# A change to a kernel

A Trainium2 kernel in Tile for eight cores. Each change is traced through the code before it is run; then its result is given, and at the end why.

## The inputs

From the reference program:

~~~python
kernel_name = 'mk_decoder_preln_d1_seqx_r4_195fe3'
~~~

The reference program's inputs, by name, type and shape, before any split over the cores:

~~~text
x: bfloat16 [16, 128, 1024]
ctx_4096: bfloat16 [16, 128, 1024]
L0_attn_Wq: bfloat16 [1024, 1024]
L0_attn_Wk: bfloat16 [1024, 256]
L0_attn_Wv: bfloat16 [1024, 256]
L0_attn_Wo: bfloat16 [1024, 1024]
L0_ffn_W_res: bfloat16 [16, 1024]
L0_ffn_W_pre: bfloat16 [4, 1024]
L0_ffn_W_post: bfloat16 [4, 1024]
L0_ffn_H_res_base: bfloat16 [4, 4]
L0_ffn_H_pre_base: bfloat16 [4]
L0_ffn_H_post_base: bfloat16 [4]
L0_ffn_gate: bfloat16 [1]
L0_ffn_W_branch: bfloat16 [256, 256]
~~~

## The kernel

This version passes the check below.

~~~python
import numpy as np
import ml_dtypes
from concourse import mybir
from concourse import replica_groups as rg
F32 = mybir.dt.float32
BF = mybir.dt.bfloat16
ALU = mybir.AluOpType
AF = mybir.ActivationFunctionType
X = mybir.AxisListType.X
NEG = -1.0e9
CORES = [list(range(8))]
SPLIT = 40
def input_shard_spec():
    s = (("core_a", "core_b", "hbm"), None, None)
    return {"x": s, "ctx_4096": s}
def _consts():
    n = 128
    t = np.arange(n)
    I = np.eye(n)
    def fwd(freqs, even):
        m = np.zeros((n, n))
        ang = 2 * np.pi * np.outer(t, freqs) / n
        m[:, :64] = np.cos(ang)
        m[:, 64:] = -np.sin(ang)
        if even:
            m[:, 64] = (-1.0) ** t
        return m
    fe = np.arange(64)
    fo = np.arange(64) + 0.5
    Fe, Fo = fwd(fe, True), fwd(fo, False)
    def inv(freqs, even, conj_first, scale):
        g1 = np.zeros((n, n))
        g2 = np.zeros((n, n))
        ang = 2 * np.pi * np.outer(freqs, t) / n
        c, s = np.cos(ang) * 2 / n, np.sin(ang) * 2 / n
        g1[:64], g1[64:] = c, c
        sgn = 1.0 if conj_first else -1.0
        g2[:64], g2[64:] = sgn * s, -sgn * s
        if even:
            g1[0] = 1.0 / n
            g1[64] = (-1.0) ** t / n
            g2[0] = 0
            g2[64] = 0
        return g1 * scale, g2 * scale
    G1, G2 = inv(fe, True, True, 1.0)
    Ge1, Ge2 = inv(fe, True, False, 0.5)
    Go1, Go2 = inv(fo, False, False, 0.5)
    D = I.copy()
    D[127, :] -= 1.0
    sel = np.zeros((n, n))
    sel[127, :] = 1.0
    invf = 1.0 / (500000.0 ** (np.arange(0, 32, 2) / 32.0))
    ang = np.outer(t, invf)
    cos = np.concatenate([np.cos(ang)] * 2, axis=1)
    sin = np.concatenate([-np.sin(ang), np.sin(ang)], axis=1)
    mN = np.where(t[None, :] > t[:, None], NEG, 0.0)
    def rep4(m):
        c = np.zeros((n, 4, n))
        for rho in range(4):
            for a in range(4):
                c[32 * rho : 32 * rho + 32, a] = m[32 * a : 32 * a + 32]
        return c.reshape(n, 4 * n)
    first = dict(ident=I, cos=cos, sin=sin)
    second = dict(mC=rep4(mN), mCT=rep4(mN.T), DFe=D @ Fe, DFo=D @ Fo, Fe=Fe, Fo=Fo, G1=G1, G2=G2, Ge1=Ge1, Ge2=Ge2, Go1=Go1, Go2=Go2, sel=sel)
    return first, second
def kernel(tc, ins, outs):
    nc = tc.nc
    V, S, T, G = nc.vector, nc.scalar, nc.tensor, nc.gpsimd
    out = outs[0]
    first, second = _consts()
    pools = []
    def bfarr(d):
        return np.concatenate([d[k] for k in d], axis=1).astype(ml_dtypes.bfloat16)
    import contextlib
    with contextlib.ExitStack() as es:
        cp = es.enter_context(tc.sbuf_pool(name="cp", bufs=1))
        wk = es.enter_context(tc.sbuf_pool(name="wk", bufs=2))
        w8 = es.enter_context(tc.sbuf_pool(name="w8", bufs=8))
        w4 = es.enter_context(tc.sbuf_pool(name="w4", bufs=4))
        big = es.enter_context(tc.sbuf_pool(name="big", bufs=1))
        wqp = es.enter_context(tc.sbuf_pool(name="wqp", bufs=2))
        psB = es.enter_context(tc.psum_pool(name="psB", bufs=1))
        NB = 8
        slots = [0.0] * NB
        sid = {}
        now = [0.0]
        def pb(dt=F32):
            w = 512 if dt == F32 else 1024
            k = min((s, i) for i, s in enumerate(slots) if s is not None)[1]
            t = psB.tile([128, w], dt, name="pb", tag="pb%d" % k)
            sid[id(t)] = (k, t)
            slots[k] = None
            return t
        def rel(t):
            slots[sid.pop(id(t))[0]] = now[0]
        def mm(o, l, r, start, stop, **kw):
            T.matmul(o, l, r, start=start, stop=stop, skip_group_check=True, **kw)
        S.preload_act_table_set("natural_log_exp_and_others")
        eps = cp.tile([128, 2], F32, name="eps")
        V.memset(eps[:, 0:1], 1e-5)
        V.memset(eps[:, 1:2], 1e-5 * 1.1920929e-07)
        wz = cp.tile([128, 512], BF, name="wz")
        V.memset(wz[:], 1.0)
        x = cp.tile([128, 2, 1024], BF, name="x")
        for b in range(2):
            nc.sync.dma_start(x[:, b], ins["x"][b])
        cst1 = cp.tile([128, sum(v.shape[1] for v in first.values())], BF, name="cst1")
        c1 = nc.inline_tensor(bfarr(first), name="cst_first")
        G.dma_start(cst1[:], c1[:, :])
        cst2 = cp.tile([128, sum(v.shape[1] for v in second.values())], BF, name="cst2")
        c2 = nc.inline_tensor(bfarr(second), name="cst_second")
        C = {}
        for tl, dd in ((cst1, first), (cst2, second)):
            o = 0
            for k, v in dd.items():
                C[k] = tl[:, o : o + v.shape[1]]
                o += v.shape[1]
        ident = C["ident"]
        wkv = cp.tile([128, 8, 512], BF, name="wkv")
        nc.sync.dma_start(wkv[:, :, 0:256], ins["L0_attn_Wk"][:, :].rearrange("(a p) n -> p a n", p=128))
        nc.sync.dma_start(wkv[:, :, 256:512], ins["L0_attn_Wv"][:, :].rearrange("(a p) n -> p a n", p=128))
        wqv = ins["L0_attn_Wq"][:, :].rearrange("(a p) n -> p a n", p=128)
        wqs = [wqp.tile([128, 8, 512], BF, name="wq") for h in range(2)]
        for h in range(2):
            for a in range(2):
                nc.sync.dma_start(wqs[h][:, 4 * a : 4 * a + 4], wqv[:, 4 * a : 4 * a + 4, 512 * h : 512 * h + 512])
        nc.sync.dma_start(cst2[:], c2[:, :])
        ctx = cp.tile([128, 2, 1024], BF, name="ctx")
        for b in range(2):
            nc.sync.dma_start(ctx[:, b], ins["ctx_4096"][b])
        wo = big.tile([128, 8, 1024], BF, name="wo", offset=0)
        wov = ins["L0_attn_Wo"][:, :].rearrange("(a p) n -> p a n", p=128)
        for a in range(2):
            nc.sync.dma_start(wo[:, 4 * a : 4 * a + 4], wov[:, 4 * a : 4 * a + 4])
        wb = cp.tile([128, 2, 256], BF, name="wb")
        nc.sync.dma_start(wb[:], ins["L0_ffn_W_branch"][:, :].rearrange("(a p) n -> p a n", p=128))
        wc = cp.tile([24, 1024], BF, name="wc")
        nc.sync.dma_start(wc[0:16], ins["L0_ffn_W_res"][:, :])
        nc.sync.dma_start(wc[16:20], ins["L0_ffn_W_pre"][:, :])
        nc.sync.dma_start(wc[20:24], ins["L0_ffn_W_post"][:, :])
        base = cp.tile([128, 25], BF, name="base")
        nc.sync.dma_start(base[:, 0:16], ins["L0_ffn_H_res_base"][:, :].flatten().partition_broadcast(128))
        nc.sync.dma_start(base[:, 16:20], ins["L0_ffn_H_pre_base"][:].partition_broadcast(128))
        nc.sync.dma_start(base[:, 20:24], ins["L0_ffn_H_post_base"][:].partition_broadcast(128))
        nc.sync.dma_start(base[:, 24:25], ins["L0_ffn_gate"][:].partition_broadcast(128))
        vO = cp.tile([128, 2, 8, 40], BF, name="vO")
        G.memset(vO[:], 1.0)
        warm = pb()
        for _ in range(12):
            mm(warm[:], wz[:, 0:128], wz[:], True, True)
        rel(warm)
        def ln_fin_t(st, tag):
            yield "V", 81, 130
            mv = wk.tile([128, 2], F32, name="mv" + tag)
            V.bn_aggr(mv[:], st[:])
            yield "S", 188, 130
            lv = wk.tile([128, 1], F32, name="lv" + tag)
            S.activation(lv[:], mv[:, 1:2], AF.Ln, bias=eps[:, 0:1])
            yield "S", 94, 150
            rs = wk.tile([128, 1], F32, name="rs" + tag)
            S.activation(rs[:], lv[:], AF.Exp, scale=-0.5)
            yield "V", 70, 130
            nmr = wk.tile([128, 1], F32, name="nmr" + tag)
            V.scalar_tensor_tensor(nmr[:], mv[:, 0:1], -1.0, rs[:], ALU.mult, ALU.mult)
            return mv, rs, nmr
        xT = cp.tile([128, 8, 2, 128], BF, name="xT")
        def ln1(b):
            st = wk.tile([128, 2, 6], F32, name="st")
            for h in range(2):
                V.bn_stats(st[:, h], x[:, b, 512 * h : 512 * h + 512])
                yield
            mv, rs, nmr = yield from ln_fin_t(st, "1")
            yield
            xh = wk.tile([128, 1024], BF, name="xh", tag="xh")
            V.tensor_scalar(xh[:], x[:, b], rs[:], nmr[:], ALU.mult, ALU.add)
            yield xh
        lns = [ln1(0), ln1(1)]
        xhs = []
        for b, n in ((0, 6), (1, 1), (0, 2), (1, 7)):
            for _ in range(n):
                r = next(lns[b])
                if r is not None and not isinstance(r, tuple):
                    xhs.append(r)
        for b in range(2):
            xh = xhs[b]
            pt = pb(BF)
            for k in range(8):
                T.transpose(pt[:, 128 * k : 128 * k + 128], xh[:, 128 * k : 128 * k + 128], ident)
            p3 = pt[:].rearrange("p (k t) -> p k t", k=8)
            S.copy(xT[:, 0:4, b], p3[:, 0:4])
            V.tensor_copy(xT[:, 4:8, b], p3[:, 4:8])
            rel(pt)
        qT = cp.tile([128, 8, 256], BF, name="qT")
        kT = cp.tile([128, 2, 256], BF, name="kT")
        def rope(q, n):
            t = w4.tile([128, 2, 512], BF, name="rt", tag="ta")
            w = 16 * n
            h3 = lambda ap: ap.rearrange("p (h d) -> p h d", d=32)
            q3, t1, t2 = h3(q), h3(t[:, 0, 0 : 32 * n]), h3(t[:, 1, 0 : 32 * n])
            cb = C["cos"].unsqueeze(1).to_broadcast([128, n, 32])
            sb = C["sin"].unsqueeze(1).to_broadcast([128, n, 32])
            yield "V", (66 + w) / 0.96, 0
            V.tensor_tensor(t1, q3, cb, op=ALU.mult)
            yield "V", (66 + w / 2) / 0.96, 0
            V.tensor_tensor(t2[:, :, 0:16], q3[:, :, 16:32], sb[:, :, 0:16], op=ALU.mult)
            yield "V", (66 + w / 2) / 0.96, 200
            V.tensor_tensor(t2[:, :, 16:32], q3[:, :, 0:16], sb[:, :, 16:32], op=ALU.mult)
            return t
        def proj(b, w):
            for h in range(2):
                yield "P", 1052, 0, 1 - h
                if h == 0:
                    p = pb()
                for a in range(4 * h, 4 * h + 4):
                    mm(p[:], xT[:, a, b], w[:, a], a == 0, a == 7)
            return p
        def t_kv(b):
            bs = slice(128 * b, 128 * b + 128)
            p = yield from proj(b, wkv)
            yield "S", 265, 150
            kn = w4.tile([128, 512], BF, name="kn", tag="tq")
            S.copy(kn[:, 0:256], p[:, 0:256])
            yield "S", 265, 0
            S.copy(vO[:, b, :, 0:32], p[:, 256:512].rearrange("p (g d) -> p g d", g=8))
            rel(p)
            t = yield from rope(kn[:, 0:256], 8)
            yield "P", 270, 0, 1
            pr = pb()
            for h in range(2):
                for i in range(2):
                    mm(pr[:, 128 * h : 128 * h + 128], t[:, i, 128 * h : 128 * h + 128], ident, i == 0, i == 1)
            yield "S", 265, 200
            S.copy(kT[:, :, bs], pr[:, 0:256].rearrange("p (h t) -> p h t", h=2))
            rel(pr)
        def t_q(b, hf):
            bs = slice(128 * b, 128 * b + 128)
            p = yield from proj(b, wqs[hf])
            yield "S", 480, 150
            qn = w4.tile([128, 512], BF, name="qn", tag="tq")
            S.copy(qn[:].rearrange("p (j r d) -> p j r d", j=4, r=4), p[:].rearrange("p (r j d) -> p j r d", j=4, r=4))
            rel(p)
            t = yield from rope(qn[:], 16)
            yield "P", 540, 0, 1
            pr = pb()
            for j in range(4):
                for i in range(2):
                    mm(pr[:, 128 * j : 128 * j + 128], t[:, i, 128 * j : 128 * j + 128], ident, i == 0, i == 1)
            yield "S", 480, 200
            S.copy(qT[:, 4 * hf : 4 * hf + 4, bs], pr[:].rearrange("p (j t) -> p j t", j=4))
            rel(pr)
        wcT = cp.tile([128, 8, 24], BF, name="wcT")
        g1 = cp.tile([128, 4], F32, name="g1")
        csum = cp.tile([128, 24], F32, name="csum")
        gi = cp.tile([128, 16], F32, name="gi")
        omg = cp.tile([128, 1], F32, name="omg")
        def t_wc():
            yield "P", 300, 0, 1
            pw = pb(BF)
            for k in range(8):
                T.transpose(pw[:, 24 * k : 24 * k + 24], wc[0:24, 128 * k : 128 * k + 128], ident[0:24, 0:24])
            yield "S", 210, 150
            S.copy(wcT[:], pw[:, 0:192].rearrange("p (k n) -> p k n", k=8))
            rel(pw)
            yield "P", 200, 0, 1
            ps = pb()
            for k in range(8):
                mm(ps[:, 0:24], wz[:, 0:128], wcT[:, k], k == 0, k == 7)
            yield "S", 80, 150
            S.copy(csum[:], ps[:, 0:24])
            rel(ps)
            yield "V", 70, 130
            G.memset(gi[:], 0.0)
            V.tensor_scalar(g1[:, 0:1], base[:, 24:25], -80.0, None, ALU.max)
            yield "S", 94, 150
            S.activation(g1[:, 1:2], g1[:, 0:1], AF.Exp, scale=-1.0)
            yield "V", 70, 130
            V.tensor_scalar(g1[:, 2:3], g1[:, 1:2], 1.0, None, ALU.add)
            yield "V", 75, 130
            V.reciprocal(g1[:, 3:4], g1[:, 2:3])
            yield "V", 70, 130
            V.tensor_scalar(omg[:], g1[:, 3:4], -1.0, 1.0, ALU.mult, ALU.add)
            yield "V", 70, 130
            V.tensor_copy(gi[:, 0:16:5], omg[:].to_broadcast([128, 4]))
        SC = 1.0 / np.sqrt(32.0)
        x1s, Hs = {}, {}
        nms = []
        for k in range(2):
            nm = cp.tile([128, 4, 4, 32], BF, name="negm%d" % k)
            G.memset(nm[:], 0.0)
            nms.append(nm)
        cxT = {b: wk.tile([128, 8, 128], BF, name="ctxT") for b in range(2)}
        def t_att(b, hf):
            bs = slice(128 * b, 128 * b + 128)
            ctxT = cxT[b]
            cx = w4.tile([128, 512], BF, name="cx", tag="tc")
            negm = nms[hf]
            PTs, pcs, pt = {}, {}, []
            def red(r):
                V.tensor_reduce(negm[:].rearrange("p b r c -> p (b r c)")[:, 32 * r : 32 * r + 388 : 129], pn[r][:].rearrange("p (j k) -> p j k", j=4), axis=X, op=ALU.max, negate=True)
                rel(pn[r])
            def ex(r):
                if r % 2 == 0:
                    PTs[r // 2] = w4.tile([128, 1024], BF, name="PT")
                S.activation(PTs[r // 2][:, 512 * (r % 2) : 512 * (r % 2) + 512], pt[r][:], AF.Exp, scale=SC)
                rel(pt[r])
            def av(rp):
                yield "P", 460, 0, 1
                pcs[rp] = pb()
                for ri in range(2):
                    r = 2 * rp + ri
                    for j in range(4):
                        o = 33 * (4 * ri + j)
                        c = 512 * ri + 128 * j
                        mm(pcs[rp][:, o : o + 33], PTs[rp][:, c : c + 128], vO[:, b, 4 * hf + r, 0:33], True, True)
                pc3 = pcs[rp][:, 0:264].rearrange("p (e d) -> p e d", e=8)
                yield "V", 120, 130
                r8 = w4.tile([128, 8], F32, name="r8")
                V.reciprocal(r8[:], pc3[:, :, 32])
                c0 = 256 * rp
                yield "V", 335, 200
                V.tensor_tensor(cx[:, c0 : c0 + 256].rearrange("p (e d) -> p e d", e=8), pc3[:, :, 0:32], r8[:].unsqueeze(2).to_broadcast([128, 8, 32]), op=ALU.mult)
                rel(pcs[rp])
            yield "P", 750, 0, 4
            pn = [pb() for r in range(4)]
            for a in range(4):
                for r in range(4):
                    rs = slice(32 * r, 32 * r + 32)
                    mm(pn[r][32 * a : 32 * a + 32].rearrange("p (j k) -> p j k", j=4), ident[rs, rs], C["mC"][rs, 128 * a : 128 * a + 128].unsqueeze(1).to_broadcast([32, 4, 128]), True, False, tile_position=(32 * r, 32 * a))
            for j in range(4):
                for r in range(4):
                    rs = slice(32 * r, 32 * r + 32)
                    mm(pn[r][:, 128 * j : 128 * j + 128], qT[rs, 4 * hf + j, bs], kT[rs, hf, bs], False, j == 3, tile_position=(32 * r, 0))
            yield "mark", "nat%d%d" % (b, hf)
            for r in range(4):
                yield "V", 598, 200 if r == 3 else 0
                red(r)
            yield "P", 270, 0, 1
            tn = pb()
            for j in range(4):
                mm(tn[:, 128 * j : 128 * j + 128], negm[:, j].rearrange("p r c -> p (r c)"), ident, True, True)
            yield "S", 480, -400
            nT = w4.tile([128, 512], BF, name="nT", tag="te")
            S.copy(nT[:], tn[:])
            now[0] += 400
            rel(tn)
            yield "P", 800, 0, 4
            for r in range(4):
                pt.append(pb())
            for a in range(4):
                for r in range(4):
                    rs = slice(32 * r, 32 * r + 32)
                    mm(pt[r][32 * a : 32 * a + 32].rearrange("p (j q) -> p j q", j=4), ident[rs, rs], C["mCT"][rs, 128 * a : 128 * a + 128].unsqueeze(1).to_broadcast([32, 4, 128]), True, False, tile_position=(32 * r, 32 * a))
            for r in range(4):
                rs = slice(32 * r, 32 * r + 32)
                mm(pt[r][:].rearrange("p (j q) -> p j q", j=4), kT[rs, hf, bs], qT[rs, 4 * hf : 4 * hf + 4, bs], False, False, tile_position=(32 * r, 0))
            yield "P", 300, 0
            for r in range(4):
                rs = slice(32 * r, 32 * r + 32)
                mm(pt[r][:], wz[rs, 0:128], nT[rs], False, True, tile_position=(32 * r, 0))
            yield "S", 480, 0
            ex(0)
            yield "S", 480, 0
            ex(1)
            yield "join", "/kv%d" % b
            yield "spawn", "a", av(0), 200
            yield "S", 480, 0
            ex(2)
            yield "S", 480, 0
            ex(3)
            yield "spawn", "b", av(1), 200
            yield "join", "a"
            yield "join", "b"
            yield "P", 240, 0, 1
            tp = pb(BF)
            for k in range(4):
                T.transpose(tp[:, 128 * k : 128 * k + 128], cx[:, 128 * k : 128 * k + 128], ident)
            yield "S", 480, 200
            S.copy(ctxT[:, 4 * hf : 4 * hf + 4].rearrange("p a q -> p (a q)"), tp[:, 0:512])
            rel(tp)
        def t_wo(b):
            ctxT = cxT[b]
            x1 = wk.tile([128, 1024], BF, name="x1")
            st = wk.tile([128, 2, 6], F32, name="st")
            for h in range(2):
                sl = slice(512 * h, 512 * h + 512)
                for half in range(2):
                    yield "P", 1060 + 260 * (1 - half), 0, 1 - half
                    if half == 0:
                        px = pb()
                        mm(px[:], ident, x[:, b, sl], True, False)
                    for m in range(4 * half, 4 * half + 4):
                        mm(px[:], ctxT[:, m], wo[:, m, sl], False, m == 7)
                yield "S", 480, 150
                S.copy(x1[:, sl], px[:])
                rel(px)
                yield "V", 602, 130
                V.bn_stats(st[:, h], x1[:, sl])
            mv, rs, nmr = yield from ln_fin_t(st, "2")
            yield "V", 320, 200
            x2h = wk.tile([128, 1024], BF, name="x2h")
            V.tensor_scalar(x2h[:], x1[:], rs[:], nmr[:], ALU.mult, ALU.add)
            x1s[b] = (x1, x2h)
        Vs = {}
        Vsp = [cp.tile([128, 2, 2, 1024], BF, name="Vsp%d" % b) for b in range(2)]
        for b in range(2):
            for h in range(2):
                for i, nm in enumerate(("Fe", "Fo")):
                    Vs[nm, b, h] = Vsp[b][:, i, 0, 512 * h : 512 * h + 512]
                    Vs[nm + "2", b, h] = Vsp[b][:, i, :, 512 * h : 512 * h + 512]
        def t_ctx(b):
            for h in range(2):
                for nm in ("Fe", "Fo"):
                    yield "P", 263, 0, 1
                    p = pb()
                    mm(p[:], C["D" + nm], ctx[:, b, 512 * h : 512 * h + 512], True, True)
                    yield "S", 480, 0
                    S.copy(Vs[nm, b, h], p[:])
                    rel(p)
            yield "D", 0, 3200
            nc.sync.dma_start(Vsp[b][0:64, :, 1], Vsp[b][64:128, :, 0])
            nc.sync.dma_start(Vsp[b][64:128, :, 1], Vsp[b][0:64, :, 0])
        def t_xat(b, h):
            x1, x2h = x1s[b]
            sl = slice(512 * h, 512 * h + 512)
            yield "P", 263, 0, 1
            p = pb()
            mm(p[:], C["Fe"], x2h[:, sl], True, True)
            yield "S", 480, 150
            qf = w4.tile([128, 512], BF, name="qf", tag="tq")
            S.copy(qf[:], p[:])
            rel(p)
            yield "V", 602, 200
            A = w4.tile([128, 2, 512], BF, name="A", tag="ta")
            V.tensor_tensor(A[:], qf[:].unsqueeze(1).to_broadcast([128, 2, 512]), Vs["Fe2", b, h], op=ALU.mult)
            yield "P", 600, 0, 1
            p = pb()
            for c in range(4):
                cs = slice(128 * c, 128 * c + 128)
                mm(p[:, cs], A[:, 0, cs], C["G1"], True, False)
                mm(p[:, cs], A[:, 1, cs], C["G2"], False, True)
            yield "S", 480, 150
            co = w4.tile([128, 4, 128], F32, name="co")
            S.copy(co[:].rearrange("p c l -> p (c l)"), p[:])
            rel(p)
            T9 = w4.tile([128, 4, 9], F32, name="T9")
            R = w4.tile([128, 4, 128], F32, name="R")
            for c in range(4):
                yield "V", 205, 0
                V.max(T9[:, c, 0:8], co[:, c])
            for c in range(4):
                yield "V", 205, 130 if c == 3 else 0
                V.match_replace(R[:, c], T9[:, c, 0:8], co[:, c], -3.0e38)
            yield "V", 602, 130
            V.tensor_reduce(T9[:, :, 8], R[:], axis=X, op=ALU.max)
            d9 = w4.tile([128, 4, 9], F32, name="d9")
            yield "V", 110, 130
            V.tensor_tensor(d9[:], T9[:], T9[:, :, 0:1].to_broadcast([128, 4, 9]), op=ALU.subtract)
            M = w4.tile([128, 4, 128], BF, name="M", tag="tm")
            E = w4.tile([128, 4, 128], BF, name="E", tag="te")
            def mask():
                yield "V", 602, 130
                V.tensor_tensor(M[:], co[:], T9[:, :, 8:9].to_broadcast([128, 4, 128]), op=ALU.is_ge)
            yield "spawn", "m", mask(), 300
            yield "S", 125, 150
            e9 = w4.tile([128, 4, 9], F32, name="e9")
            S.activation(e9[:], d9[:], AF.Exp)
            yield "V", 106, 150
            s9 = w4.tile([128, 4], F32, name="s9")
            V.tensor_reduce(s9[:], e9[:], axis=X, op=ALU.add)
            yield "S", 97, 150
            l9 = w4.tile([128, 4], F32, name="l9")
            S.activation(l9[:], s9[:], AF.Ln)
            yield "V", 73, 150
            nb = w4.tile([128, 4], F32, name="nb")
            V.scalar_tensor_tensor(nb[:], T9[:, :, 0], -1.0, l9[:], ALU.mult, ALU.subtract)
            for c in range(4):
                yield "S", 293, 150 if c == 3 else 0
                S.activation(E[:, c], co[:, c], AF.Exp, bias=nb[:, c : c + 1])
            yield "join", "m"
            yield "V", 335, 200
            W = w4.tile([128, 4, 128], BF, name="W", tag="tw")
            V.tensor_tensor(W[:], E[:], M[:], op=ALU.mult)
            yield "P", 240, 0, 1
            pt = pb(BF)
            for c in range(4):
                T.transpose(pt[:, 128 * c : 128 * c + 128], W[:, c], ident)
            yield "S", 480, 200
            WT = w4.tile([128, 512], BF, name="WT", tag="tc")
            S.copy(WT[:], pt[:, 0:512])
            rel(pt)
            yield "P", 530, 0, 2
            ps = []
            for f in ("e", "o"):
                p = pb()
                mm(p[:], C["F" + f], WT[:], True, True)
                ps.append(p)
            prs = {}
            def prod(fi, f):
                yield "S", 480, 150
                wf = w4.tile([128, 512], BF, name="wf", tag="tq")
                S.copy(wf[:], ps[fi][:])
                rel(ps[fi])
                yield "V", 602, 200
                prs[f] = w4.tile([128, 2, 512], BF, name="pr", tag="ta")
                V.tensor_tensor(prs[f][:], wf[:].unsqueeze(1).to_broadcast([128, 2, 512]), Vs["F" + f + "2", b, h], op=ALU.mult)
            yield "spawn", "e", prod(0, "e"), 0
            yield "spawn", "o", prod(1, "o"), 0
            yield "join", "e"
            yield "P", 1050, 0, 1
            px = pb()
            mm(px[:], C["sel"], ctx[:, b, sl], True, False)
            mm(px[:], ident, x1[:, sl], False, False)
            for i in (1, 2):
                mm(px[:], C["Ge%d" % i], prs["e"][:, i - 1], False, False)
            yield "join", "o"
            yield "P", 530, 0
            for i in (1, 2):
                mm(px[:], C["Go%d" % i], prs["o"][:, i - 1], False, i == 2)
            if (b, "x2") not in Hs:
                Hs[b, "x2"] = wk.tile([128, 1024], BF, name="x2", tag="xh")
                Hs[b, "st"] = wk.tile([128, 2, 6], F32, name="st")
            yield "S", 480, 150
            S.copy(Hs[b, "x2"][:, sl], px[:])
            rel(px)
            if (b, "x2T") not in Hs:
                Hs[b, "x2T"] = wk.tile([128, 1024], BF, name="x2T", bufs=2)
            x2T = Hs[b, "x2T"]
            def tr():
                yield "P", 240, 0, 1
                pt = pb(BF)
                for k in range(4):
                    T.transpose(pt[:, 128 * k : 128 * k + 128], Hs[b, "x2"][:, 512 * h + 128 * k : 512 * h + 128 * k + 128], ident)
                yield "S", 480, 200
                S.copy(x2T[:, sl], pt[:, 0:512])
                rel(pt)
            yield "spawn", "t", tr(), 0
            yield "V", 602, 130
            V.bn_stats(Hs[b, "st"][:, h], Hs[b, "x2"][:, sl])
            yield "join", "t"
        def t_ffa(b):
            x2 = Hs[b, "x2"]
            x2T = Hs[b, "x2T"]
            kk = wk.tile([128, 2, 4, 4], F32, name="kk")
            G.memset(kk[:], 0.0)
            mv = wk.tile([128, 2], F32, name="mv3")
            yield "V", 81, 130
            V.bn_aggr(mv[:], Hs[b, "st"][:])
            al = wk.tile([128, 4], F32, name="al")
            yield "S", 188, 130
            S.activation(al[:, 0:1], mv[:, 1:2], AF.Ln, bias=eps[:, 1:2], scale=1.0 + 1.1920929e-07)
            yield "S", 94, 150
            S.activation(al[:, 1:2], al[:, 0:1], AF.Exp, scale=-0.5)
            yield "P", 300, 0, 1
            pl = pb()
            for k in range(8):
                mm(pl[:, 0:24], x2T[:, 128 * k : 128 * k + 128], wcT[:, k], k == 0, k == 7)
            yield "V", 70, 130
            V.scalar_tensor_tensor(al[:, 2:3], mv[:, 0:1], -1.0, al[:, 1:2], ALU.mult, ALU.mult)
            L0 = wk.tile([128, 24], F32, name="L0")
            yield "V", 90, 130
            V.scalar_tensor_tensor(L0[:], csum[:], al[:, 2:3], base[:, 0:24], ALU.mult, ALU.add)
            L = wk.tile([128, 24], F32, name="L")
            yield "V", 90, 130
            V.scalar_tensor_tensor(L[:], pl[:, 0:24], al[:, 1:2], L0[:], ALU.mult, ALU.add)
            rel(pl)
            Hs[b, "L"] = (L, mv)
            yield "mark", "L%d" % b
            L4 = L[:, 0:16].rearrange("p (i j) -> p i j", i=4)
            rm = wk.tile([128, 4], F32, name="rm")
            yield "V", 85, 130
            V.tensor_reduce(rm[:], L4, axis=X, op=ALU.max)
            Z1 = wk.tile([128, 4, 4], F32, name="Z1")
            yield "V", 85, 130
            V.tensor_tensor(Z1[:], L4, rm[:].unsqueeze(2).to_broadcast([128, 4, 4]), op=ALU.subtract)
            cm = wk.tile([128, 4], F32, name="cm")
            yield "V", 85, 130
            V.tensor_reduce(cm[:], Z1[:].rearrange("p i j -> p j i"), axis=X, op=ALU.max)
            W = wk.tile([128, 4, 4], F32, name="Wz")
            yield "V", 85, 130
            V.scalar_tensor_tensor(W[:], cm[:].unsqueeze(1).to_broadcast([128, 4, 4]), -3.7, Z1[:], ALU.add, ALU.max)
            WT = W[:].rearrange("p i j -> p j i")
            dd = wk.tile([128, 2, 4, 3], F32, name="dd")
            yield "V", 85, 0
            V.tensor_tensor(dd[:, 0], W[:, :, 0:3], W[:, :, 1:4], op=ALU.subtract)
            yield "V", 85, 130
            V.tensor_tensor(dd[:, 1], WT[:, :, 0:3], WT[:, :, 1:4], op=ALU.subtract)
            vr = wk.tile([128, 4, 4], F32, name="vr")
            yield "S", 107, -107
            S.activation(vr[:], W[:, 3].unsqueeze(1).to_broadcast([128, 4, 4]), AF.Exp, scale=10.0)
            de = wk.tile([128, 2, 4, 3], F32, name="de")
            yield "V", 91, 130
            V.tensor_tensor(de[:], dd[:], dd[:, :, 3:4].to_broadcast([128, 2, 4, 3]), op=ALU.subtract)
            yield "S", 113, 150
            S.activation(kk[:, :, :, 1:4], de[:], AF.Exp, scale=10.0)
            Hs[b] = dict(W=W, kr=kk[:, 0], kc=kk[:, 1], vr=vr)
        def t_pp(b):
            x2 = Hs[b, "x2"]
            L, mv = Hs[b, "L"]
            lv = wk.tile([128, 1], F32, name="lv3")
            yield "S", 188, 130
            S.activation(lv[:], mv[:, 1:2], AF.Ln, bias=eps[:, 0:1])
            rs = wk.tile([128, 1], F32, name="rs3")
            yield "S", 94, 150
            S.activation(rs[:], lv[:], AF.Exp, scale=-0.5)
            nmr = wk.tile([128, 1], F32, name="nmr3")
            yield "V", 70, 130
            V.scalar_tensor_tensor(nmr[:], mv[:, 0:1], -1.0, rs[:], ALU.mult, ALU.mult)
            x3 = wk.tile([128, 1024], BF, name="x3")
            for h in range(2):
                yield "S", 670, 200
                S.activation(x3[:, 512 * h : 512 * h + 512], x2[:, 512 * h : 512 * h + 512], AF.Identity, scale=rs[:], bias=nmr[:])
            L2 = L[:, 16:24].rearrange("p (i j) -> p i j", i=2)
            rm = wk.tile([128, 2], F32, name="rm2")
            yield "V", 80, 130
            V.tensor_reduce(rm[:], L2, axis=X, op=ALU.max)
            Z = wk.tile([128, 2, 4], F32, name="Z2")
            yield "V", 80, 130
            V.tensor_tensor(Z[:], L2, rm[:].unsqueeze(2).to_broadcast([128, 2, 4]), op=ALU.subtract)
            E = wk.tile([128, 2, 4], F32, name="E2")
            yield "S", 100, 150
            S.activation(E[:], Z[:], AF.Exp)
            r1 = wk.tile([128, 2], F32, name="r1")
            yield "V", 80, 130
            V.tensor_reduce(r1[:], E[:], axis=X, op=ALU.add)
            r2 = wk.tile([128, 2], F32, name="r2")
            yield "V", 85, 130
            V.reciprocal(r2[:], r1[:])
            hpp = wk.tile([128, 8], F32, name="hpp")
            yield "V", 80, 130
            V.tensor_tensor(hpp[:].rearrange("p (i j) -> p i j", i=2), E[:], r2[:].unsqueeze(2).to_broadcast([128, 2, 4]), op=ALU.mult)
            W = Hs[b]["W"]
            A = wk.tile([128, 4, 4], F32, name="A1")
            yield "V", 85, 130
            V.tensor_tensor(A[:], W[:], W[:, 3:4].to_broadcast([128, 4, 4]), op=ALU.subtract)
            B = wk.tile([128, 4, 4], F32, name="B1")
            yield "V", 85, 130
            V.tensor_tensor(B[:], A[:], A[:, :, 3:4].to_broadcast([128, 4, 4]), op=ALU.subtract)
            Pe = wk.tile([128, 4, 4], F32, name="Pe")
            yield "S", 107, 150
            S.activation(Pe[:], B[:], AF.Exp, scale=10.0)
            Pg = wk.tile([128, 4, 4], F32, name="Pg")
            yield "V", 85, 130
            V.tensor_scalar(Pg[:], Pe[:], g1[:, 3:4], None, ALU.mult)
            dpre = wk.tile([128, 4, 128], BF, name="dpre")
            dpost = wk.tile([128, 4, 128], BF, name="dpost")
            for n in range(4):
                yield "S", 293, 200
                S.activation(dpre[:, n], ident, AF.Copy, scale=hpp[:, n : n + 1])
            yield "P", 460, 0, 1
            pp = pb()
            for c in range(2):
                for n in range(4):
                    mm(pp[:, 128 * c : 128 * c + 128], x3[:, 256 * n + 128 * c : 256 * n + 128 * c + 128], dpre[:, n], n == 0, n == 3)
            for n in range(4):
                yield "S", 293, 200
                S.activation(dpost[:, n], ident, AF.Copy, scale=hpp[:, 4 + n : 5 + n])
            xp = wk.tile([128, 256], BF, name="xp")
            yield "S", 265, 200
            S.copy(xp[:], pp[:, 0:256])
            rel(pp)
            yield "P", 260, 0, 1
            py = pb()
            for c in range(2):
                mm(py[:, 0:256], xp[:, 128 * c : 128 * c + 128], wb[:, c], c == 0, c == 1)
            y = wk.tile([128, 256], BF, name="y")
            yield "S", 265, 200
            S.copy(y[:], py[:, 0:256])
            rel(py)
            Hs[b].update(x2=x2, x3=x3, y=y, dpost=dpost, Pg=Pg)
        def t_sink(b):
            kr, kc, v = Hs[b]["kr"], Hs[b]["kc"], Hs[b]["vr"]
            fl = "p i j -> p (i j)"
            def recip(d, s, it):
                sb = s[:, :, 3].unsqueeze(1).to_broadcast([128, 4, 4])
                if b == 0 and it >= SPLIT:
                    yield "V", 119, 0
                    V.reciprocal(d[:, 0:2], sb[:, 0:2])
                    yield "V", 119, 127
                    V.reciprocal(d[:, 2:4], sb[:, 2:4])
                else:
                    yield "V", 169, 127
                    V.reciprocal(d[:], sb)
            for it in range(50):
                s1 = wk.tile([128, 4, 4], F32, name="s1")
                yield "V", 82, 127
                V.tensor_tensor_scan(s1[:].rearrange(fl), kr.rearrange(fl), v[:].rearrange(fl), initial=0.0, op0=ALU.mult, op1=ALU.add)
                ur = wk.tile([128, 4, 4], F32, name="ur")
                yield from recip(ur, s1, it)
                s2 = wk.tile([128, 4, 4], F32, name="s2")
                yield "V", 82, 127
                V.tensor_tensor_scan(s2[:].rearrange(fl), kc.rearrange(fl), ur[:].rearrange(fl), initial=0.0, op0=ALU.mult, op1=ALU.add)
                if it == 49:
                    T1 = wk.tile([128, 4, 4], F32, name="T1")
                    yield "V", 85, 0
                    V.tensor_tensor(T1[:], Hs[b]["Pg"][:], ur[:, 0].unsqueeze(2).to_broadcast([128, 4, 4]), op=ALU.mult)
                v = wk.tile([128, 4, 4], F32, name="vn")
                yield from recip(v, s2, it)
                if b == 1 and it >= 44:
                    yield "spawn", "w%d" % it, warmup(v, it), 0
            H2 = wk.tile([128, 4, 4], F32, name="H2")
            yield "V", 85, 130
            V.tensor_tensor(H2[:], T1[:], v[:], op=ALU.mult)
            H3 = wk.tile([128, 16], F32, name="H3")
            yield "V", 85, 130
            V.tensor_tensor(H3[:], H2[:].rearrange("p i j -> p (i j)"), gi[:], op=ALU.add)
            Hs[b]["H3"] = H3
        wps = []
        def warmup(v, it):
            wu = wk.tile([128, 16], BF, name="wu")
            yield "S", 107, 150
            S.copy(wu[:], v[:].rearrange("p i j -> p (i j)"))
            yield "P", 860, 0, 0 if wps else 1
            if not wps:
                wps.append(pb())
            for _ in range(4):
                mm(wps[0][0:16, :], wu[:], wz[:], True, True)
            if it == 49:
                rel(wps[0])
        mine = {(b, i): cp.tile([128, 256], BF, name="mine%d%d" % (b, i)) for b in range(2) for i in range(4)}
        def t_base(b):
            x2, y, dpost = (Hs[b][k] for k in ("x2", "y", "dpost"))
            yield "P", 860, 0, 4
            Hs[b]["pos"] = [pb() for i in range(4)]
            for i in range(4):
                po = Hs[b]["pos"][i]
                mm(po[:, 0:256], ident, x2[:, 256 * i : 256 * i + 256], True, False)
                mm(po[:, 0:256], dpost[:, i], y[:], False, False)
        def t_ffb(b):
            x3, H3, pos = (Hs[b][k] for k in ("x3", "H3", "pos"))
            dgs = [w4.tile([128, 4, 128], BF, name="dg", tag="tm") for i in range(4)]
            def mix(i, ev, t):
                yield "P", 430, 0
                for j in range(4):
                    mm(pos[i][:, 0:256], dgs[i][:, j], x3[:, 256 * j : 256 * j + 256], False, j == 3)
                yield ev, t, 0
                (S.copy if ev == "S" else V.tensor_copy)(mine[b, i][:], pos[i][:, 0:256])
                rel(pos[i])
            def dga(i):
                for j in range(4):
                    yield "S", 293, 130 * (j == 3)
                    S.activation(dgs[i][:, j], ident, AF.Copy, scale=H3[:, 4 * i + j : 4 * i + j + 1])
                yield "spawn", "m", mix(i, "S", 265), 0
                yield "join", "m"
            yield "spawn", "a", dga(3), 0
            for i in range(3):
                for j in range(4):
                    yield "V", 105, 0
                    V.tensor_scalar(dgs[i][:, j], ident, H3[:, 4 * i + j : 4 * i + j + 1], None, ALU.mult)
                yield "spawn", "m%d" % i, mix(i, "SSV"[i], 265 if i < 2 else 331), 200
            for k in ("m0", "m1", "m2", "a"):
                yield "join", k
        every = big.tile([128, 8, 2, 1024], BF, name="every", offset=0)
        orr = out[:, :, :].rearrange("(r b) p n -> b p r n", b=2)
        ccs = []
        def t_send(b):
            yield "G", 100, 0
            if b == 0:
                ccs.append(es.enter_context(tc.collective(replica_groups=CORES, shared_outs=[every[:]], sems=6)))
            cc = ccs[0]
            for arm in tc.SwitchCoreId([mybir.EngineType.Pool, mybir.EngineType.SP], n=128):
                rank = arm.logical % 8
                dst = rg.logical_to_physical_core_id(arm.logical - rank, arm.node_id_4)
                peer = rg.CoreAddress.from_physical(dst)
                mask = rg.get_dma_mask_from_physical(arm.pa.phys, dst)
                n = sum(bin(rg.get_dma_mask_from_physical(rg.logical_to_physical_core_id(arm.logical - rank + r, arm.node_id_4), dst)).count("1") for r in range(8))
                for i in range(4):
                    sl = slice(256 * i, 256 * i + 256)
                    sem = cc.sems[i // 2] if b == 0 else cc.sems[2 + i]
                    cc.remote_dma(every[:, rank, b, sl], mine[b, i][:], remote_sem=sem, pid=peer.pnc, routing_id=peer.rid, dma_engine_mask=mask)
                    if rank == 0 and (b == 1 or i % 2 == 1):
                        if b == 0:
                            sl = slice(256 * i - 256, 256 * i + 256)
                        cc.wait_inc(sem, n * (2 - b), acquire=[every[:, :, b, sl]])
                        nc.sync.dma_start(orr[b][:, :, sl], every[:, :, b, sl])
        tasks, active, done = {}, [], {}
        free = {}
        seq = [0]
        def task(name, fn, args=(), deps=(), at=0, prio=50):
            tasks[name] = (fn, args, list(deps), at, prio)
        def start(name, gen, ready, prio):
            seq[0] += 1
            t = [ready, prio, seq[0], name, gen, None]
            active.append(t)
            advance(t)
        def jn(t, r):
            return r[1][1:] if r[1][0] == "/" else t[3] + "/" + r[1]
        def advance(t):
            r = next(t[4], None)
            while r is not None and r[0] in ("spawn", "join", "mark"):
                if r[0] == "spawn":
                    start(t[3] + "/" + r[1], r[2], t[0] + r[3], t[1])
                elif r[0] == "mark":
                    done[r[1]] = t[0]
                else:
                    k = jn(t, r)
                    if k not in done:
                        break
                    t[0] = max(t[0], done[k])
                r = next(t[4], None)
            t[5] = r
            if r is None:
                active.remove(t)
                done[t[3]] = t[0]
        task("wc", t_wc, at=28000, prio=40)
        for b in range(2):
            p = 20 * b
            task("kv%d" % b, t_kv, (b,), at=6800 + 2200 * b, prio=p)
            for hf in range(2):
                task("q%d%d" % (b, hf), t_q, (b, hf), at=9900 + 3200 * hf, prio=p + 1 + 2 * hf)
                task("att%d%d" % (b, hf), t_att, (b, hf), ["kv%d" % b, "q%d%d" % (b, hf)], 14000, p + 2 + 2 * hf)
            task("ctx%d" % b, t_ctx, (b,), at=16000 + 2000 * b, prio=p + 5)
            task("wo%d" % b, t_wo, (b,), ["att%d0" % b, "att%d1" % b], prio=p + 6)
            for h in range(2):
                task("xat%d%d" % (b, h), t_xat, (b, h), ["wo%d" % b, "ctx%d" % b], prio=p + 7 + h)
            task("ffa%d" % b, t_ffa, (b,), ["xat%d0" % b, "xat%d1" % b, "wc"], prio=p + 9)
            task("pp%d" % b, t_pp, (b,), ["ffa%d" % b], prio=80)
            task("base%d" % b, t_base, (b,), ["pp%d" % b, "sink0"] if b else ["pp0"], prio=81)
            task("sink%d" % b, t_sink, (b,), ["ffa%d" % b], prio=75 - 5 * b)
            task("ffb%d" % b, t_ffb, (b,), ["sink%d" % b, "base%d" % b], prio=60 + b)
            task("send%d" % b, t_send, (b,), ["ffb%d" % b], prio=90)
        log = []
        SLACK = 0
        while tasks or active:
            for name in list(tasks):
                fn, args, deps, at, prio = tasks[name]
                if all(d in done for d in deps):
                    del tasks[name]
                    start(name, fn(*args), max([at] + [done[d] for d in deps]), prio)
            cand, weak, again = [], [], False
            held = []
            for t in sorted(active, key=lambda t: (t[1], t[2])):
                r = t[5]
                if r[0] == "join":
                    if jn(t, r) in done:
                        t[0] = max(t[0], done[jn(t, r)])
                        advance(t)
                        again = True
                        break
                    continue
                st = max(t[0], free.get(r[0], 0))
                if len(r) > 3 and r[3]:
                    fs = sorted(s for s in slots if s is not None)
                    k = r[3] + sum(n for rt, n in held if rt <= st)
                    st0 = max(st, fs[r[3] - 1] if len(fs) >= r[3] else 1e18)
                    st = max(st, fs[k - 1] if len(fs) >= k else 1e18)
                    held.append((t[0], r[3]))
                    if st0 < 1e18:
                        weak.append((st0, t[1], t[2], t))
                if st < 1e18:
                    cand.append((st, t[1], t[2], t))
            if again:
                continue
            cand = cand or weak
            s1 = next((c[0] for c in cand if c[3][3] == "sink1"), None)
            if s1 is not None:
                cand = [c for c in cand if c[3][5][0] != "V" or c[3][3] == "sink1" or c[1] < 60 or not c[0] <= s1 < c[0] + c[3][5][1] - 46]
            c0 = min(cand, key=lambda c: c[0])
            st, _, _, t = min((c for c in cand if c[3][5][0] == c0[3][5][0] and c[0] <= c0[0] + SLACK), key=lambda c: (c[1], c[2]))
            r = t[5]
            free[r[0]] = st + r[1]
            t[0] = st + r[1] + r[2]
            now[0] = t[0]
            log.append((st, r[0], r[1], t[3]))
            advance(t)
~~~

## The check

Each version is built for the chip and then run in the instruction-level simulator with its race detector on. The run must end, and the outputs must be finite and agree with the reference within bounds. A version can fail by a data race, a semaphore race, a deadlock, NaN or inf, wrong values, a read of memory that it has not written, or a refusal by the build. The simulator fills memory that was never written with NaN and refuses most reads of bytes that still belong to an earlier tile. Tile gives a tile its slot at its first write; tiles of one tag take their slots in the order in which the code first writes them, while other ready work may be reordered; a deadlock over slots is found when the kernel is built. The race detector takes semaphore waits and drains, with what follows from them, as order. Queue order serves between TensorE's matmuls and transposes, except in the row-tile case below; on another engine it does not order a compute instruction's write after an earlier compute instruction's read, whatever the distance. It also counts as data races, when nothing orders them, two engines on one PSUM bank and 32-partition quadrant, reads included; two matmuls from different row tiles of one tiling mode into one bank and quadrant; and two Pool instructions in which different Q7 cores both read or both write the same 16 partitions, the cores being counted from each operand's start partition. A wait on an engine's compute instruction covers its earlier compute instructions. Most reads of SBUF or PSUM bytes last written under another tensor's name are refused, padding included.

## Change 1, to the kernel above

~~~diff
--- before.py
+++ after.py
@@ -695,7 +695,7 @@
                     V.tensor_tensor(T1[:], Hs[b]["Pg"][:], ur[:, 0].unsqueeze(2).to_broadcast([128, 4, 4]), op=ALU.mult)
                 v = wk.tile([128, 4, 4], F32, name="vn")
                 yield from recip(v, s2, it)
-                if b == 1 and it >= 44:
+                if b == 1 and it >= 43:
                     yield "spawn", "w%d" % it, warmup(v, it), 0
             H2 = wk.tile([128, 4, 4], F32, name="H2")
             yield "V", 85, 130
@@ -709,10 +709,10 @@
             wu = wk.tile([128, 16], BF, name="wu")
             yield "S", 107, 150
             S.copy(wu[:], v[:].rearrange("p i j -> p (i j)"))
-            yield "P", 860, 0, 0 if wps else 1
+            yield "P", 650, 0, 0 if wps else 1
             if not wps:
                 wps.append(pb())
-            for _ in range(4):
+            for _ in range(3 if it < 49 else 1):
                 mm(wps[0][0:16, :], wu[:], wz[:], True, True)
             if it == 49:
                 rel(wps[0])
@@ -735,20 +735,28 @@
                 yield ev, t, 0
                 (S.copy if ev == "S" else V.tensor_copy)(mine[b, i][:], pos[i][:, 0:256])
                 rel(pos[i])
-            def dga(i):
-                for j in range(4):
-                    yield "S", 293, 130 * (j == 3)
-                    S.activation(dgs[i][:, j], ident, AF.Copy, scale=H3[:, 4 * i + j : 4 * i + j + 1])
-                yield "spawn", "m", mix(i, "S", 265), 0
-                yield "join", "m"
-            yield "spawn", "a", dga(3), 0
-            for i in range(3):
-                for j in range(4):
-                    yield "V", 105, 0
-                    V.tensor_scalar(dgs[i][:, j], ident, H3[:, 4 * i + j : 4 * i + j + 1], None, ALU.mult)
-                yield "spawn", "m%d" % i, mix(i, "SSV"[i], 265 if i < 2 else 331), 200
-            for k in ("m0", "m1", "m2", "a"):
-                yield "join", k
+            def dg(e, ijs):
+                for i, j in ijs:
+                    yield e, dict(V=163, S=293, G=574)[e], 0
+                    s = H3[:, 4 * i + j : 4 * i + j + 1]
+                    if e == "S":
+                        S.activation(dgs[i][:, j], ident, AF.Copy, scale=s)
+                    else:
+                        (V if e == "V" else G).tensor_scalar(dgs[i][:, j], ident, s, None, ALU.mult)
+                    left[i] -= 1
+                    if left[i] == 0:
+                        yield "spawn", "m", mix(i, "SSVS"[i] if b else "S", 331 if b and i == 2 else 265), 200
+                        yield "join", "m"
+            left = [4] * 4
+            ij = lambda i, js: [(i, j) for j in js]
+            if b == 0:
+                work = dict(S=ij(0, range(4)) + ij(1, range(4)) + ij(2, (2, 3)), G=ij(2, (0, 1)) + ij(3, range(4)))
+            else:
+                work = dict(V=ij(0, range(4)) + ij(1, range(4)) + ij(2, (3,)), S=ij(3, range(4)) + ij(2, (2,)), G=ij(2, (0, 1)))
+            for e in work:
+                yield "spawn", e, dg(e, work[e]), 0
+            for e in work:
+                yield "join", e
         every = big.tile([128, 8, 2, 1024], BF, name="every", offset=0)
         orr = out[:, :, :].rearrange("(r b) p n -> b p r n", b=2)
         ccs = []
~~~

### Trace

1. The diff, hunk by hunk.
- Hunk 1, `t_sink`: warmup is spawned from `it >= 43` instead of 44, for b = 1. Touches tag `wu` (pool wk, 2 slots) and `wps[0]`.
- Hunk 2, `warmup`: the modelled cost goes from 860 to 650, and there are 3 matmuls (1 at `it == 49`) into `wps[0][0:16, :]`.
- Hunk 3, `t_ffb`: the 16 blocks `dgs[i][:, j]` (tag `tm`, pool w4, 4 slots) are spread over S, G and V. `mix(i)` is spawned and joined by whichever worker brings `left[i]` to 0. New instruction: `G.tensor_scalar(dgs[i][:, j], ident, s, None, ALU.mult)`. Touches `pos[i]`, `mine[b, i]`, `H3` and `ident`.

2. Warmup. It is spawned for it = 43..49, seven times. Each matmul has `start=True, stop=True` into one bank, all from the same row tile, and nothing reads `wps[0]`. `rel(wps[0])` runs at it = 49. Could an earlier warmup write after that release? All have the priority of `sink1` and rising `seq`, their S copies are issued in the order of `it`, and w49's P step is ready last. So the release comes after the other writes. The warmups are never joined, but the loop `while tasks or active` drains them.

3. PSUM bank count. There are 8 banks. `base0` takes 4 (`pos`) and holds them until the four `mix` steps of `ffb0` release them. `base1` takes 4 more once `pp1` and `sink0` are done. `wps` needs 1. In the worst case both `pos` sets are live and w43 finds no bank. It then has `st = 1e18` and is left out of `cand`. A later warmup evaluates `0 if wps else 1` while `wps` is still empty and also asks for 1. `ffb0` depends on `sink0` and `base0` only and needs no new bank, since its `yield "P", 430, 0` has no count. It therefore goes on and frees four banks. If `base1` is the one starved, the same releases serve it. The scheduler always keeps a candidate.

4. Coverage of the 16 blocks.
- b = 0: S has (0,0..3), (1,0..3), (2,2), (2,3). G has (2,0), (2,1), (3,0..3). That is 10 + 6 = 16, each block once.
- b = 1: V has (0,0..3), (1,0..3), (2,3). S has (3,0..3), (2,2). G has (2,0), (2,1). That is 9 + 5 + 2 = 16.

The scalar `H3[:, 4 * i + j]` is indexed as before. `left[i]` is decremented after the instruction is emitted, so `mix(i)` is traced after all four writes of `dgs[i]`, and Tile adds the read-after-write waits for the matmul. `left` is bound before the first spawn runs a generator body.

5. The engine for `mix`: `"SSVS"[i] if b else "S"` gives S for all of b = 0, and S, S, V, S for b = 1. Both engines may read PSUM. G never evacuates a bank, so the PSUM rule for GpSimd is not met. Each `pos[i]` bank has the PE writes and then one reader.

6. The reused name "m". A worker can spawn "m" more than once. For b = 0 the S worker finishes i = 0 and spawns `ffb0/S/m`, joins it, and `done["ffb0/S/m"]` is set when that mix ends. It finishes i = 1 and spawns a second `ffb0/S/m`. In `advance`, `k = jn(t, r)` is already in `done`, so the join passes at once and the worker continues while mix(1) is still active. Does `ffb0` end before mix(1) has written `mine[0, 1]`? `send0` depends on `ffb0` and reads `mine[b, i][:]` in `cc.remote_dma`. If that were traced first, it would read a tile with no writer.

7. Running b = 0 by hand, with T as the start and no rival S work.
- S: (0,0..3) end at T+1172. Mix(0) is ready at T+1372, P runs to T+1802, and the S copy ends at T+2067. The worker resumes there.
- S: (1,0..3) end at T+3239. Mix(1) is ready at T+3439, P ends at about T+3869.
- S: (2,2) runs T+3239..3532 and (2,3) runs to T+3825.
- G: (2,0), (2,1) end at T+1148, and (3,0..3) end at T+3444. Mix(3) is `ffb0/G/m`, a first use, so it is properly joined. It is ready at T+3644, P runs T+3869..4299, and the copy ends near T+4564.
- S brings `left[2]` to 0 at T+3825, since G's two blocks were done long before. It spawns mix(2) as a third `ffb0/S/m`. The join passes at once, the list is exhausted, and `done["ffb0/S"]` = T+3825.

The worst case is therefore mix(2), not mix(1): it is unjoined and has no later work behind it.

8. What bounds `ffb0`? It joins S, then G. `done["ffb0/G"]` follows mix(3). Mix(2) is ready at T+4025, waits for P until T+4299, ends P at T+4729, and its S copy starts at T+4729. Mix(3)'s copy starts at T+4299 and ends at T+4564. That step is picked first, the G worker ends, and `ffb0` is done at T+4564.

9. `send0` starts with `yield "G", 100, 0` at `st` = T+4564, with G free since T+3444. The scheduler takes the smallest `st`. Mix(2)'s copy stands at T+4729, so `send0` is advanced first. It traces `cc.remote_dma(every[:, rank, b, sl], mine[b, i][:], ...)` for i = 2 before `S.copy(mine[0, 2][:], pos[2][:, 0:256])` exists. No other line writes `mine[0, 2]`.

10. Does rival work change the order? S work from `pp1` (priority 80) or from the warmups only delays the S worker while G is unaffected, which widens the gap. Mix(3) then ends even earlier relative to (2,3). If `base0` is done and `sink0` gates the start, all workers begin together. Mix(2) cannot finish before T+3825+200+430. With mix(1) and mix(3) ahead of it on P, its copy starts later than the end of `ffb0`.

11. b = 1. V ends (0,·) at T+652, and mix(0) ends at T+1547. V ends (1,·) at T+2199 and spawns an unjoined mix(1). (2,3) ends at T+2362. S ends (3,·) at T+1172, mix(3) ends near T+2067, and (2,2) ends near T+2360. The last finisher spawns mix(2) under a name already in `done`. `ffb1` ends near T+2362 with mix(1) and mix(2) untraced, so `send1` reads `mine[1, 1]` and `mine[1, 2]` early as well.

12. The remaining places. `G.tensor_scalar` has all operands in SBUF starting at partition 0, so each Q7 core stays on its own 16 partitions. The Trainium skill does not say whether a pointer scalar with bf16 data is accepted there. The four `dgs` tiles fit the 4 slots of `tm`.

13. Forecast. The unjoined `mix` lets `t_send` be traced ahead of the only write of `mine[0, 2]`, and likewise for `mine[1, 1]` and `mine[1, 2]`. The trace order is fixed, so this holds on every run. The remote DMA reads a tile that has no earlier writer and no slot yet. A refusal at build is possible, and so is NaN carried to the output. The fault itself is a read of unwritten memory, and that ranks first.

Verdict before the run: it reads memory that it has not written, or goes out of bounds (chance of passing: 3 in 100).

### Result

The version read memory that it had not written, or went out of bounds.

~~~text
concourse.bass_interp.WorkerFailure: Worker process crashed during simulation: 8 (exit code 1)
Worker 8 raised RuntimeError: Attempt to read data for sbuf tensor mine01_234 (id: 47) accessed memory that's uninitialized
~~~

## Trying a fix

Step 6 found it: every mix of a worker shares the key "ffb0/S/m", so only the first join waits. mine01_234 (id 47) is `mine[0, 1]`, whose only write is the unjoined mix(1); `send0` reads it in order before `mine[0, 2]`. Each mix needs its own name.

~~~diff
--- before.py
+++ after.py
@@ -746,6 +746,6 @@
                     left[i] -= 1
                     if left[i] == 0:
-                        yield "spawn", "m", mix(i, "SSVS"[i] if b else "S", 331 if b and i == 2 else 265), 200
-                        yield "join", "m"
+                        yield "spawn", "m%d" % i, mix(i, "SSVS"[i] if b else "S", 331 if b and i == 2 else 265), 200
+                        yield "join", "m%d" % i
             left = [4] * 4
             ij = lambda i, js: [(i, j) for j in js]
~~~

Each `i` reaches `left[i] == 0` once, so each key is new and no worker ends before its mixes are traced. `ffb0` and `ffb1` then finish after all four writes of `mine`, for both sends. A mix needs only P and S or V and no new bank, so the added joins cannot block in a circle. The shifted trace order could still expose a slot deadlock over `tm` or `vn`, or trouble in the new Pool instruction; both seem unlikely. Chance of passing: 88 in 100.

The patched version passed the check.

The run confirms that separate join names remove the early read. It does not prove the Pool `tensor_scalar` hunk alone, and the patched version was not run on a chip. The patch cures the fault. It gives up emitting a worker's next blocks during its mix; joins after the loop would keep that overlap. The sentence on the key "ffb0/S/m" fits the S worker of `ffb0` only. The key is built from the worker's own name, so G's is `ffb0/G/m`, and the V worker of `ffb1` repeats `ffb1/V/m`.

## Why change 1 failed

The deciding rule is in the kernel's own scheduler: `advance` holds a join only `if k not in done`, and `done` is never cleared. After its second mix is spawned, the S worker emits (2,2) and (2,3) in 586 modelled units, while that mix needs at least 200 + 430 = 630 before its copy can start. If G's mix(3) has already ended, `ffb0` is done first. That rival S or P work brought about this order is likely (schedule not run).

Before the change, `t_ffb` used `"m"` once, in `dga(3)`, and `"m%d" % i` for the other three mixes, and joined all of them. On a chip the DMA would send stale SBUF bytes into `every` and on to `out`.

The trace in hindsight. Step 6 decided it. Step 7's "The worst case is therefore mix(2), not mix(1)" missed the reported tile, which `t_send` reads before that of i = 2. The sums in steps 7 to 9 rest on "no rival S work", and step 10 did not retest mix(1) under rivals. Its "while G is unaffected" is also too strong: the G worker joins mix(3), whose matmuls run on P and whose copy runs on S, so rival work can delay that join. The result settles step 13: the build did not refuse, and the step's list of tiles read early leaves out `mine[0, 1]`. Step 12's `G.tensor_scalar` stands in the patched version, accepted by build and simulator only. The early reads that step 11 traces for b = 1 were not reported, but share the cause, and the patched names close them too.

To carry over. When a change lets one worker spawn and join subtasks inside a loop, in a tracing scheduler that records finished names for good, check that every spawn that is joined has a full key, parent's name included, that no earlier subtask has recorded. Then check, for each unjoined subtask, whether the consumer of its tile can be traced before the tile's only write.
